# A change to a kernel

A Trainium2 kernel in Tile for eight cores. Each change is traced through the code before it is run; then its result is given, and at the end why.

## The inputs

From the reference program:

~~~python
kernel_name = 'mk_seq_preln_d1_jaxref_r4_a30834'
~~~

The reference program's inputs, by name, type and shape, before any split over the cores:

~~~text
L0_attn_x: bfloat16 [8, 512, 256]
L0_attn_w_aq: bfloat16 [256, 8, 128]
L0_attn_w_ak: bfloat16 [256, 8, 128]
L0_attn_w_av: bfloat16 [256, 8, 128]
L0_attn_w_ao: bfloat16 [8, 128, 256]
L0_ffn_centroids: bfloat16 [8, 256]
L0_ffn_ln_g: bfloat16 [8, 256]
L0_ffn_ln_b: bfloat16 [8, 256]
L0_ffn_w1: bfloat16 [8, 1024, 256]
L0_ffn_b1: bfloat16 [8, 1024]
L0_ffn_w2: bfloat16 [8, 256, 1024]
L0_ffn_b2: bfloat16 [8, 256]
~~~

## The kernel

This version passes the check below.

~~~python
import numpy as np
import ml_dtypes
import concourse.bass as bass
from concourse import mybir
from concourse.masks import make_identity
from concourse.replica_groups import get_cc_xor_peer_info
A = mybir.AluOpType
AF = mybir.ActivationFunctionType
AX = mybir.AxisListType
BF = mybir.dt.bfloat16
F32 = mybir.dt.float32
U32 = mybir.dt.uint32
I16 = mybir.dt.int16
I32 = mybir.dt.int32
ET = mybir.EngineType
PSUM = bass.MemoryType.PSUM
CORES = ("core_a", "core_b", "hbm")
T, D, H, DH, E, F = 512, 256, 8, 128, 8, 1024
NT = T // 128
CAP = 112
EPS = 1e-5
QK_LIMIT = float((60 * DH) ** 2)
def input_shard_spec():
    return {
        "L0_attn_x": (CORES, None, None),
        "L0_ffn_w1": (CORES, None, None),
        "L0_ffn_w2": (CORES, None, None),
    }
def _rope_tables():
    half = DH // 2
    pos = np.arange(T, dtype=np.float32)
    dims = np.arange(half, dtype=np.float32)
    freqs = np.power(np.float32(10000.0), -dims / np.float32(half)).astype(np.float32)
    ang = freqs[:, None] * pos[None, :]
    cos = np.concatenate([np.cos(ang)] * 2, axis=0)
    sin = np.concatenate([np.sin(ang)] * 2, axis=0)
    return np.stack([cos, sin], axis=1).astype(ml_dtypes.bfloat16)
def kernel(tc, ins, outs):
    nc = tc.nc
    V, S, G, PE = nc.vector, nc.scalar, nc.gpsimd, nc.tensor
    groups = [list(range(8))]
    pid = nc.sync.partition_id()
    rope_dram = nc.inline_tensor(_rope_tables(), name="rope_tables")
    with (
        tc.tile_pool(name="const", bufs=1) as cp,
        tc.tile_pool(name="work", bufs=2) as wp,
        tc.tile_pool(name="psum", bufs=2, space=PSUM) as pp,
    ):
        def big(dtype=F32):
            return pp.tile([128, 2, 512], F32, name="big", tag="big", bufs=2)
        def small_ps(shape, dtype=F32):
            return pp.tile(shape, dtype, name="sm", tag="sm", bufs=4)
        def load(shape, src, name, tag=None, dtype=BF):
            t = cp.tile(shape, dtype, name=name, tag=tag or name)
            nc.sync.dma_start(out=t[:], in_=src)
            return t
        xin = cp.tile([128, NT, D], BF, name="xin")
        xv = ins["L0_attn_x"][0].rearrange("(n p) d -> p n d", p=128)
        for i in range(2):
            nc.sync.dma_start(out=xin[:, 2 * i:2 * i + 2, :], in_=xv[:, 2 * i:2 * i + 2, :])
        w1n = load([128, 8, D], ins["L0_ffn_w1"][0].rearrange("(n p) d -> p n d", p=128), "w1n")
        wq = load([128, 2, H, DH], ins["L0_attn_w_aq"][:, :, :].rearrange("(n p) h d -> p n h d", p=128), "wq")
        wk = load([128, 2, H, DH], ins["L0_attn_w_ak"][:, :, :].rearrange("(n p) h d -> p n h d", p=128), "wk")
        rope = load([128, 2, T], rope_dram[:, :, :], "rope")
        wv = load([128, 2, H, DH], ins["L0_attn_w_av"][:, :, :].rearrange("(n p) h d -> p n h d", p=128), "wv")
        w2n = load([128, 2, F], ins["L0_ffn_w2"][0].rearrange("(n p) f -> p n f", p=128), "w2n")
        WX = D + 16
        rows = cp.tile([8, 3 * D + F], BF, name="rows")
        nc.sync.dma_start(out=rows[:, 0:D], in_=ins["L0_ffn_centroids"][:, :])
        nc.sync.dma_start(out=rows[:, D:2 * D], in_=ins["L0_ffn_ln_g"][:, :])
        nc.sync.dma_start(out=rows[:, 2 * D:3 * D], in_=ins["L0_ffn_ln_b"][:, :])
        nc.sync.dma_start(out=rows[:, 3 * D:3 * D + F], in_=ins["L0_ffn_b1"][:, :])
        wo = cp.tile([128, H, WX], BF, name="wo")
        nc.sync.dma_start(out=wo[:, :, 0:D], in_=ins["L0_attn_w_ao"][:, :, :].rearrange("h d m -> d h m"))
        b2r = load([8, D], ins["L0_ffn_b2"][:, :], "b2r")
        warm = cp.tile([128, 512], BF, name="warm")
        V.memset(warm[:], 0.0)
        ident = cp.tile([128, 128], BF, name="ident")
        make_identity(nc, ident[:])
        ones = cp.tile([128, 128], BF, name="ones")
        V.memset(ones[:], 1.0)
        halves = cp.tile([128, 2], BF, name="halves")
        V.memset(halves[:], 0.0)
        V.memset(halves[0:64, 0:1], 1.0)
        V.memset(halves[64:128, 1:2], 1.0)
        nhalf = cp.tile([128, 4], F32, name="nhalf")
        V.memset(nhalf[:], -0.5)
        eoff = cp.tile([1, E], BF, name="eoff")
        for e in range(E):
            V.memset(eoff[:, e:e + 1], float(e * CAP))
        order = tc.manual_schedule(engines={ET.PE, ET.DVE})
        order.__enter__()
        ps = small_ps([128, 512])
        for i in range(8):
            PE.matmul(ps[:], warm[:, 0:128], warm[:], start=True, stop=True)
        xrT = cp.tile([128, 2, T], BF, name="xrT")
        ps = small_ps([128, 2, T], BF)
        for t in range(NT):
            for d in range(2):
                PE.transpose(ps[:, d, t * 128:(t + 1) * 128], xin[:, t, d * 128:(d + 1) * 128], ident[:])
        S.activation(xrT[:], ps[:], AF.Copy)
        wmine = cp.tile([128, 2, 2048], BF, name="wmine")
        wall = cp.tile([128, 2, E, 2048], BF, name="wall")
        def prep_weights(half):
            for q in range(2):
                ps = small_ps([128, 8, 128], BF)
                for j in range(8):
                    if half == 0:
                        PE.transpose(ps[:, j, :], w1n[:, j, q * 128:(q + 1) * 128], ident[:])
                    else:
                        fb, dh = 4 * q + j // 2, j % 2
                        PE.transpose(ps[:, j, :], w2n[:, dh, fb * 128:(fb + 1) * 128], ident[:])
                dst = wmine[:, half, q * 1024:(q + 1) * 1024].rearrange("p (a b) -> p a b", a=8)
                S.activation(dst, ps[:], AF.Copy)
        xn = cp.tile([128, NT, D], BF, name="xn", tag="t_xn")
        xT = cp.tile([128, 2, T], BF, name="xT")
        wqk = cp.tile([128, 2, 8, 2, 2, 64], BF, name="wqk", tag="wqk")
        psx = small_ps([128, 2, T], BF)
        def split_heads(which, w):
            V.tensor_copy(
                wqk[:, which, :, :, :, :].rearrange("p g c h d -> p g h c d"),
                w[:].rearrange("p m (g h) (c d) -> p (m g) h c d", h=2, c=2),
            )
        if True:
            for i in range(2):
                mv = wp.tile([128, 2, 2], F32, name="mv1", bufs=2)
                for t in range(2):
                    st = wp.tile([128, 6], F32, name="st1", bufs=4)
                    V.bn_stats(st[:], xin[:, 2 * i + t, :])
                    V.bn_aggr(mv[:, t, :], st[:])
                rs = wp.tile([128, 2], F32, name="rs1", bufs=2)
                V.tensor_scalar(rs[:], mv[:, :, 1], EPS, None, A.add)
                G.tensor_tensor(rs[:], rs[:], nhalf[:, 0:2], A.pow)
                if i == 0:
                    mv0, rs0 = mv, rs
            prep_weights(0)
            for i, (mv, rs) in enumerate(((mv0, rs0), (mv, rs))):
                for t in range(2):
                    n = 2 * i + t
                    V.tensor_scalar(xn[:, n, :], xin[:, n, :], mv[:, t, 0:1], rs[:, t:t + 1], A.subtract, A.mult)
                    for d in range(2):
                        PE.transpose(psx[:, d, n * 128:(n + 1) * 128], xn[:, n, d * 128:(d + 1) * 128], ident[:])
            split_heads(0, wq)
            V.tensor_copy(xT[:], psx[:])
            split_heads(1, wk)
        ab = cp.tile([128, 4, 2, 2, T], BF, name="ab", tag="ab")
        raws, sqs, tops = {}, {}, {}
        def project(hp, which):
            ps = big()
            for c in range(2):
                for m in range(2):
                    PE.matmul(
                        ps[:, c, :], wqk[:, which, 4 * m + hp, c, :, :].rearrange("p h d -> p (h d)"), xT[:, m, :],
                        start=(m == 0), stop=(m == 1),
                    )
            raw = wp.tile([128, 2, T], BF, name="raw", bufs=3)
            S.activation(raw[:], ps[:], AF.Copy)
            raws[hp, which] = raw
            sq = wp.tile([128, 2, T], BF, name="sq", bufs=2)
            if hp < 2:
                G.tensor_tensor(sq[:], raw[:], raw[:], A.mult)
            else:
                S.activation(sq[:], ps[:], AF.Square)
            sqs.setdefault(hp, []).append(sq)
        def rotate(hp, which):
            raw = raws[hp, which]
            m1 = wp.tile([128, 2, T], BF, name="m1", bufs=1)
            m2 = wp.tile([128, 2, T], BF, name="m2", bufs=1)
            V.tensor_tensor(m1[:], raw[:], rope[:, 0:1, :].broadcast_to([128, 2, T]), A.mult)
            V.tensor_tensor(m2[:], raw[:], rope[:, 1:2, :].broadcast_to([128, 2, T]), A.mult)
            V.tensor_tensor(ab[:, hp, which, 0, :], m1[:, 0, :], m2[:, 1, :], A.subtract)
            V.tensor_tensor(ab[:, hp, which, 1, :], m1[:, 1, :], m2[:, 0, :], A.add)
        vaug = cp.tile([128, NT, H, DH + 1], BF, name="vaug")
        G.memset(vaug[:, :, :, DH:DH + 1], 1.0)
        def project_v(t):
            ps = big()
            for c in range(2):
                for m in range(2):
                    PE.matmul(
                        ps[:, c, :], xT[:, m, t * 128:(t + 1) * 128], wv[:, m, 4 * c:4 * c + 4, :],
                        start=(m == 0), stop=(m == 1),
                    )
            S.activation(vaug[:, t, :, 0:DH], ps[:].rearrange("p a (b c) -> p (a b) c", b=4), AF.Copy)
        place = {0: (0, 0), 1: (1, 0), 2: (2, 0), 3: (1, 384)}
        onrm = cp.tile([128, NT, H, DH], BF, name="onrm", tag="onrm")
        oT = cp.tile([128, H, T], BF, name="oT")
        pts = {}
        ops = {}
        def scores(hp, n):
            width = (512, 512, 256)[n]
            ps = big()
            for j in (j for j in range(4) if place[j][0] == n):
                o = place[j][1]
                w = (4 - j) * 128
                for c in range(2):
                    for h in range(2):
                        rows_ = slice(h * 64, (h + 1) * 64)
                        PE.matmul(
                            ps[:, h, o:o + w], ab[rows_, hp, 1, c, j * 128:(j + 1) * 128],
                            ab[rows_, hp, 0, c, j * 128:T],
                            start=(c == 0), stop=(c == 1),
                        )
            pt = wp.tile([128, 2, width], BF, name=f"pt{n}")
            S.activation(pt[:], ps[:, :, 0:width], AF.Exp, scale=esc[:, hp:hp + 1])
            for j in (j for j in range(4) if place[j][0] == n):
                o = place[j][1]
                G.affine_select(
                    pt[:, :, o:o + 128], pt[:, :, o:o + 128], [[0, 2], [1, 128]], A.is_ge, 0.0,
                    base=0, channel_multiplier=-1,
                )
            pts[hp, n] = pt
        esc = cp.tile([128, 4], F32, name="esc")
        bps = {}
        def bound(hp, which):
            if which == 0:
                bps[hp] = small_ps([128, 2, NT, 2])
            ps = bps[hp]
            if True:
                for t in range(NT):
                    for c in range(2):
                        PE.matmul(
                            ps[:, which, t, :], sqs[hp][which][:, c, t * 128:(t + 1) * 128], halves[:],
                            start=(c == 0), stop=(c == 1),
                        )
            if which == 0:
                return
            top = wp.tile([128, 2, 2], BF, name="top")
            V.tensor_reduce(top[:], ps[:].rearrange("p w t h -> p w h t"), AX.X, A.max)
            tops[hp] = top
        def bound2(hp):
            pt_ = small_ps([2, 2, 128], BF)
            for which in range(2):
                PE.transpose(pt_[:, which, :], tops[hp][:, which, :], ident[:])
            lim = wp.tile([2, 2], F32, name="lim")
            V.tensor_reduce(lim[:], pt_[:], AX.X, A.max)
            bad = wp.tile([2, 1], BF, name="bad")
            V.tensor_scalar(bad[:], lim[:, 0:1], lim[:, 1:2], QK_LIMIT, A.mult, A.is_gt)
            tops[hp] = bad
        def bound3(hp):
            pc = small_ps([128, 1])
            PE.matmul(pc[:], ones[0:2, :], tops[hp][:], start=True, stop=True)
            V.tensor_scalar(esc[:, hp:hp + 1], pc[:], 0.5, 1.0 / DH, A.is_lt, A.mult)
        def av(hp, i):
            ps = small_ps([128, 2, DH + 1])
            for h in range(2):
                for j in range(i + 1):
                    n, o = place[j]
                    o += (i - j) * 128
                    PE.matmul(
                        ps[:, h, :], pts[hp, n][:, h, o:o + 128], vaug[:, j, 2 * hp + h, :],
                        start=(j == 0), stop=(j == i),
                    )
            ops[hp, i] = ps
        def norm(hp, i):
            ps = ops[hp, i]
            rl = wp.tile([128, 2, 1], F32, name="rl", bufs=4)
            V.reciprocal(rl[:], ps[:, :, DH:DH + 1])
            if True:
                V.tensor_tensor(
                    onrm[:, i, 2 * hp:2 * hp + 2, :], ps[:, :, 0:DH], rl[:].broadcast_to([128, 2, DH]), A.mult
                )
            else:
                for h in range(2):
                    S.activation(onrm[:, i, 2 * hp + h, :], ps[:, h, 0:DH], AF.Copy, scale=rl[:, h, :])
        flips = {}
        def flip(hp, blocks=range(NT)):
            if hp not in flips:
                flips[hp] = small_ps([128, 2, T], BF)
            for h in range(2):
                for i in blocks:
                    PE.transpose(flips[hp][:, h, i * 128:(i + 1) * 128], onrm[:, i, 2 * hp + h, :], ident[:])
            cols = slice(blocks[0] * 128, (blocks[-1] + 1) * 128)
            V.tensor_copy(oT[:, 2 * hp:2 * hp + 2, cols], flips[hp][:, :, cols])
        iota = cp.tile([128, E * CAP], I16, name="iota", tag="w2n")
        G.iota(iota[:], [[1, E * CAP]], base=0, channel_multiplier=0)
        iota8 = cp.tile([128, 1, E], F32, name="iota8")
        G.iota(iota8[:, 0, :], [[1, E]], base=0, channel_multiplier=0, allow_small_or_imprecise_dtypes=True)
        upper = cp.tile([128, 128], BF, name="upper")
        G.affine_select(upper[:], ones[:], [[1, 128]], A.is_gt, 0.0, base=0, channel_multiplier=-1)
        cT = cp.tile([128, 2, 16], BF, name="cT")
        colp = cp.tile([128, 12, 8], F32, name="colp")
        woT = cp.tile([128, 2, H, DH], BF, name="woT", tag="wk")
        chl = wp.tile([8, 2, D], BF, name="chl", bufs=1)
        def centroid_parts():
            cmean = wp.tile([8, 1], F32, name="cmean")
            V.tensor_reduce(cmean[:], rows[:, 0:D], AX.X, A.add)
            V.tensor_scalar(cmean[:], cmean[:], 1.0 / D, None, A.mult)
            cc_ = wp.tile([8, D], F32, name="cc_", bufs=1)
            V.tensor_scalar(cc_[:], rows[:, 0:D], cmean[:], None, A.subtract)
            V.tensor_copy(chl[:, 0, :], cc_[:])
            V.tensor_tensor(chl[:, 1, :], cc_[:], chl[:, 0, :], A.subtract)
        def columns():
            ps = small_ps([128, 16, 8], BF)
            for c in range(4):
                PE.transpose(ps[:, c, :], chl[:, c % 2, (c // 2) * 128:(c // 2 + 1) * 128], ident[0:8, 0:8])
            for c in range(12):
                PE.transpose(ps[:, 4 + c, :], rows[:, D + c * 128:D + (c + 1) * 128], ident[0:8, 0:8])
            V.tensor_copy(cT[:].rearrange("p a (b c) -> p (a b) c", b=2), ps[:, 0:4, :])
            V.tensor_copy(colp[:], ps[:, 4:16, :])
        def flip_wo(m):
            ps = small_ps([128, H, DH], BF)
            for h in range(H):
                PE.transpose(ps[:, h, :], wo[:, h, m * 128:(m + 1) * 128], ident[:])
            V.tensor_copy(woT[:, m, :, :], ps[:])
        def project_centroids():
            ps = small_ps([128, H, 8])
            for h in range(H):
                for k in range(4):
                    m, part = k // 2, k % 2
                    PE.matmul(
                        ps[:, h, :], woT[:, m, h, :], cT[:, m, part * 8:(part + 1) * 8], start=(k == 0), stop=(k == 3)
                    )
            V.tensor_copy(wo[:, :, D:D + 8], ps[:])
            V.tensor_tensor(wo[:, :, D + 8:D + 16], ps[:], wo[:, :, D:D + 8], A.subtract)
        def send_weights():
            with tc.collective(replica_groups=groups, shared_outs=[wall[:]], sems=2) as cc:
                incs = [
                    cc.remote_dma_broadcast_einops(
                        wall[:, half, :, :], wmine[:, half, :], remote_sem=cc.sems[half], repeat="R p f -> S p R f"
                    )
                    for half in range(2)
                ]
                for half in range(2):
                    cc.wait_inc(cc.sems[half], incs[half], acquire=[wall[:, half, :, :]])
        def avn(hp, i):
            av(hp, i)
            norm(hp, i)
        order.__exit__(None, None, None)
        project(0, 0)
        project(0, 1)
        rotate(0, 0)
        project_v(0)
        project_v(1)
        bound(0, 0)
        bound(0, 1)
        rotate(0, 1)
        project(1, 0)
        bound2(0)
        project(1, 1)
        bound3(0)
        project_v(2)
        project_v(3)
        rotate(1, 0)
        bound(1, 0)
        bound(1, 1)
        scores(0, 0)
        prep_weights(1)
        send_weights()
        rotate(1, 1)
        scores(0, 1)
        bound2(1)
        project(2, 0)
        scores(0, 2)
        project(2, 1)
        bound3(1)
        bound(2, 0)
        avn(0, 0)
        avn(0, 1)
        rotate(2, 0)
        scores(1, 0)
        bound(2, 1)
        avn(0, 2)
        avn(0, 3)
        rotate(2, 1)
        scores(1, 1)
        bound2(2)
        project(3, 0)
        scores(1, 2)
        flip(0)
        bound3(2)
        project(3, 1)
        avn(1, 0)
        avn(1, 1)
        bound(3, 0)
        rotate(3, 0)
        scores(2, 0)
        avn(1, 2)
        bound(3, 1)
        avn(1, 3)
        scores(2, 1)
        rotate(3, 1)
        flip_wo(0)
        bound2(3)
        scores(2, 2)
        flip(1)
        centroid_parts()
        bound3(3)
        avn(2, 0)
        avn(2, 1)
        scores(3, 0)
        avn(2, 2)
        flip_wo(1)
        scores(3, 1)
        avn(2, 3)
        columns()
        scores(3, 2)
        flip(2)
        project_centroids()
        zn = cp.tile([128, NT, D], BF, name="zn", tag="t_xn")
        base = cp.tile([128, NT, D], F32, name="base", tag="wq")
        onehot = cp.tile([128, NT, E], BF, name="onehot")
        mx = cp.tile([128, NT, 8], F32, name="mx")
        mi = cp.tile([128, NT, 8], U32, name="mi")
        slot = cp.tile([128, NT, 1], F32, name="slot")
        rs2 = cp.tile([128, NT, 2], F32, name="rs2")
        mvs = cp.tile([128, NT, 2], F32, name="mvs")
        pm = cp.tile([128, NT, E * CAP], BF, name="pm", tag="wqk")
        x2 = [big(), big()]
        def x2_ps(t):
            return x2[t // 2][:, t % 2, :]
        def out_proj(t, heads):
            for h in heads:
                PE.matmul(
                    x2_ps(t)[:, 0:WX], oT[:, h, t * 128:(t + 1) * 128], wo[:, h, :], start=(h == 0), stop=(h == H - 1)
                )
            if heads[0] == 0:
                for m in range(2):
                    PE.matmul(
                        x2_ps(t)[:, D:WX], xrT[:, m, t * 128:(t + 1) * 128], cT[:, m, :], start=False, stop=False,
                    )
                PE.matmul(x2_ps(t)[:, 0:D], ident[:], xin[:, t, :], start=False, stop=False)
        poss = {}
        def choose(t):
            ps = x2_ps(t)
            aff = wp.tile([128, 8], F32, name="aff")
            V.tensor_reduce(aff[:], ps[:, D:WX].rearrange("p (x e) -> p e x", x=2), AX.X, A.add)
            V.max(mx[:, t, :], aff[:])
            V.max_index(mi[:, t, :], mx[:, t, :], aff[:])
            idx = wp.tile([128, 1], F32, name="idx")
            V.tensor_copy(idx[:], mi[:, t, 0:1])
            V.tensor_scalar(onehot[:, t, :], iota8[:, 0, :], idx[:], None, A.is_equal)
            pp_ = small_ps([128, E])
            PE.matmul(pp_[:], ones[0:1, :], eoff[:], start=True, stop=False)
            for u in range(t):
                PE.matmul(pp_[:], ones[:], onehot[:, u, :], start=False, stop=False)
            PE.matmul(pp_[:], upper[:], onehot[:, t, :], start=False, stop=True)
            poss[t] = pp_
        def stats(t):
            ps = x2_ps(t)
            mv = mvs[:, t, :]
            st = wp.tile([128, 6], F32, name="st2", bufs=4)
            V.bn_stats(st[:], ps[:, 0:D])
            V.bn_aggr(mv, st[:])
            r2 = rs2[:, t, :]
            V.tensor_scalar(r2[:, 0:1], mv[:, 1:2], EPS, None, A.add)
            V.tensor_scalar(r2[:, 1:2], mv[:, 1:2], 1.0 + EPS, EPS * EPS, A.mult, A.add)
            G.tensor_tensor(r2, r2, nhalf[:, 0:2], A.pow)
        def place_tokens(t):
            junk = wp.tile([128, E], F32, name="junk")
            V.tensor_tensor(junk[:], poss[t][:], onehot[:, t, :], A.mult)
            V.tensor_reduce(slot[:, t, :], junk[:], AX.X, A.add)
            V.tensor_scalar(pm[:, t, :], iota[:], slot[:, t, :], None, A.is_equal)
        def normalise(t):
            ps = x2_ps(t)
            r2 = rs2[:, t, :]
            nb = wp.tile([128, 2], F32, name="nb", bufs=4)
            V.tensor_scalar(nb[:], r2, mvs[:, t, 0:1], -1.0, A.mult, A.mult)
            S.activation(zn[:, t, :], ps[:, 0:D], AF.Identity, scale=r2[:, 1:2], bias=nb[:, 1:2])
            sc = wp.tile([128, 1], F32, name="sc", bufs=4)
            V.tensor_scalar(sc[:], r2[:, 0:1], 1.0, None, A.add)
            S.activation(base[:, t, :], ps[:, 0:D], AF.Identity, scale=sc[:], bias=nb[:, 0:1])
        HS = 4 * CAP
        def gather(ps, half, d, ts):
            for t in ts:
                PE.matmul(
                    ps[:, 0:HS], zn[:, t, d * 128:(d + 1) * 128], pm[:, t, half * HS:(half + 1) * HS],
                    start=(t == 0), stop=(t == NT - 1),
                )
        first, last = list(range(H - 2)), [H - 2, H - 1]
        avn(3, 0)
        avn(3, 1)
        avn(3, 2)
        avn(3, 3)
        out_proj(0, first)
        flip(3, [0])
        out_proj(1, first)
        flip(3, [1])
        out_proj(0, last)
        flip(3, [2])
        out_proj(2, first)
        out_proj(1, last)
        flip(3, [3])
        out_proj(3, first)
        out_proj(2, last)
        out_proj(3, last)
        for t in range(NT):
            choose(t)
            if t > 0:
                place_tokens(t - 1)
            stats(t)
            if t > 0:
                normalise(t - 1)
        place_tokens(NT - 1)
        normalise(NT - 1)
        gp = [small_ps([128, 512]) for d in range(2)]
        for d in range(2):
            gather(gp[d], 0, d, range(3))
        xs = cp.tile([128, 2, E, CAP], BF, name="xs", tag="w1n")
        def gathered(ps, half, d):
            for e4 in range(4):
                e = half * 4 + e4
                src = ps[:, e4 * CAP:(e4 + 1) * CAP]
                if d == 0:
                    S.activation(
                        xs[:, d, e, :], src, AF.Identity, scale=colp[:, d, e:e + 1], bias=colp[:, 2 + d, e:e + 1]
                    )
                else:
                    V.tensor_scalar(
                        xs[:, d, e, :], src, colp[:, d, e:e + 1], colp[:, 2 + d, e:e + 1], A.mult, A.add
                    )
        for d in range(2):
            gather(gp[d], 0, d, [3])
            gathered(gp[d], 0, d)
        gb = big()
        for d in range(2):
            gather(gb[:, d, :], 1, d, range(NT))
            gathered(gb[:, d, :], 1, d)
        alpha = cp.tile([128, NT, 1], F32, name="alpha")
        def gate():
            V.scalar_tensor_tensor(alpha[:], mx[:, :, 0:1], -1.0, rs2[:, :, 0:1], A.mult, A.mult)
            V.tensor_scalar(alpha[:], alpha[:], 80.0, None, A.min)
            S.activation(alpha[:], alpha[:], AF.Exp)
            V.tensor_scalar(alpha[:], alpha[:], 1.0, None, A.add)
            V.reciprocal(alpha[:], alpha[:])
        gate()
        pc = small_ps([1, E])
        for t in range(NT):
            PE.matmul(pc[:], ones[:, 0:1], onehot[:, t, :], start=(t == 0), stop=(t == NT - 1))
        checks = cp.tile([1, 4], F32, name="checks")
        redo = cp.tile([1, 1], I32, name="redo")
        V.tensor_reduce(checks[:, 0:1], pc[:], AX.X, A.max)
        V.tensor_reduce(checks[:, 1:2], esc[0:1, :], AX.X, A.min)
        V.tensor_scalar(checks[:, 2:3], checks[:, 0:1], CAP + 0.5, None, A.is_gt)
        V.tensor_scalar(checks[:, 3:4], checks[:, 1:2], 0.5 / DH, None, A.is_lt)
        V.tensor_tensor(redo[:], checks[:, 2:3], checks[:, 3:4], A.max)
        again = nc.values_load(
            redo[0:1, 0:1], engines=[ET.PE, ET.DVE, ET.Activation, ET.Pool], min_val=0, max_val=1
        )
        pmT = cp.tile([128, E, T], BF, name="pmT", tag="onrm")
        ohT = cp.tile([8, T], BF, name="ohT")
        def flip_onehot():
            ps = small_ps([8, T], BF)
            for t in range(NT):
                PE.transpose(ps[:, t * 128:(t + 1) * 128], onehot[:, t, :], ident[:])
            V.tensor_copy(ohT[:], ps[:])
        def transpose_pm(e2):
            ps = small_ps([128, 2, T], BF)
            for e_ in range(2):
                e = 2 * e2 + e_
                for t in range(NT):
                    PE.transpose(ps[0:CAP, e_, t * 128:(t + 1) * 128], pm[:, t, e * CAP:(e + 1) * CAP], ident[:])
            V.tensor_copy(pmT[0:CAP, 2 * e2:2 * e2 + 2, :], ps[0:CAP, :, :])
        ysb = cp.tile([128, E, D], BF, name="ysb", tag="wv")
        comb = [small_ps([128, 2, D]) for i in range(2)]
        def cview(t):
            return comb[t // 2][:, t % 2, :]
        def expert(e):
            ps = big()
            hps = ps[:].rearrange("p a (b c) -> p (a b) c", b=4)
            for fb in range(8):
                for d in range(2):
                    PE.matmul(
                        hps[:, fb, 0:CAP], wall[:, 0, e, d * 1024 + fb * 128:d * 1024 + (fb + 1) * 128], xs[:, d, e, :],
                        start=(d == 0), stop=(d == 1),
                    )
            hid = wp.tile([128, 8, CAP], BF, name="hid", tag="pt0")
            for fb in range(8):
                b1c = colp[:, 4 + fb, e:e + 1]
                if fb % 2 == 0:
                    S.activation(hid[:, fb, :], hps[:, fb, 0:CAP], AF.Relu, bias=b1c)
                else:
                    V.tensor_scalar(hid[:, fb, :], hps[:, fb, 0:CAP], b1c, 0.0, A.add, A.max)
            return hid
        def expert2(e, hid):
            ps = small_ps([128, D])
            for fb in range(8):
                PE.matmul(
                    ps[0:CAP, :], hid[:, fb, :], wall[:, 1, e, fb * 256:(fb + 1) * 256], start=(fb == 0), stop=(fb == 7)
                )
            if e % 2 == 0:
                V.tensor_copy(ysb[0:CAP, e, :], ps[0:CAP, :])
            else:
                S.activation(ysb[0:CAP, e, :], ps[0:CAP, :], AF.Copy)
        def combine(e):
            for t in range(NT):
                PE.matmul(
                    cview(t), pmT[0:CAP, e, t * 128:(t + 1) * 128], ysb[0:CAP, e, :],
                    start=False, stop=(e == E - 1 and t % 2 == 1),
                )
        hid = expert(0)
        flip_onehot()
        for t in range(NT):
            PE.matmul(cview(t), ohT[:, t * 128:(t + 1) * 128], b2r[:], start=(t % 2 == 0), stop=False)
        for e in range(E):
            nxt = expert(e + 1) if e + 1 < E else None
            if e < 4:
                transpose_pm(e)
            expert2(e, hid)
            hid = nxt
            if e > 0:
                combine(e - 1)
        combine(E - 1)
        outb = cp.tile([128, NT, D], BF, name="outb", tag="rope")
        for t in range(NT):
            V.scalar_tensor_tensor(outb[:, t, :], cview(t), alpha[:, t, :], base[:, t, :], A.mult, A.add)
        def exact():
            on2 = cp.tile([128, NT, H, DH], BF, name="on2", tag="onrm")
            for h in range(H):
                hp, rows_ = h // 2, slice((h % 2) * 64, (h % 2 + 1) * 64)
                for i in range(NT):
                    w = (i + 1) * 128
                    ps = small_ps([128, T])
                    for c in range(2):
                        PE.matmul(
                            ps[:, 0:w], ab[rows_, hp, 0, c, i * 128:w], ab[rows_, hp, 1, c, 0:w],
                            start=(c == 0), stop=(c == 1),
                        )
                    sc = wp.tile([128, T], F32, name="sc_", tag="m1", bufs=1)
                    V.tensor_copy(sc[:, 0:w], ps[:, 0:w])
                    G.affine_select(
                        sc[:, i * 128:w], sc[:, i * 128:w], [[-1, 128]], A.is_ge, -1e30, base=0, channel_multiplier=1
                    )
                    top = wp.tile([128, 1], F32, name="top2")
                    V.tensor_reduce(top[:], sc[:, 0:w], AX.X, A.max)
                    V.tensor_scalar(top[:], top[:], -1.0 / DH, None, A.mult)
                    pr = wp.tile([128, T], BF, name="pr_", tag="m2", bufs=1)
                    S.activation(pr[:, 0:w], sc[:, 0:w], AF.Exp, scale=1.0 / DH, bias=top[:])
                    pt_ = small_ps([128, NT, 128], BF)
                    for j in range(i + 1):
                        PE.transpose(pt_[:, j, :], pr[:, j * 128:(j + 1) * 128], ident[:])
                    prT = wp.tile([128, NT, 128], BF, name="prT", tag="raw", bufs=3)
                    V.tensor_copy(prT[:, 0:i + 1, :], pt_[:, 0:i + 1, :])
                    po = small_ps([128, DH + 1])
                    for j in range(i + 1):
                        PE.matmul(po[:], prT[:, j, :], vaug[:, j, h, :], start=(j == 0), stop=(j == i))
                    rl = wp.tile([128, 1], F32, name="rl2")
                    V.reciprocal(rl[:], po[:, DH:DH + 1])
                    V.tensor_scalar(on2[:, i, h, :], po[:, 0:DH], rl[:], None, A.mult)
                pt_ = small_ps([128, T], BF)
                for i in range(NT):
                    PE.transpose(pt_[:, i * 128:(i + 1) * 128], on2[:, i, h, :], ident[:])
                V.tensor_copy(oT[:, h, :], pt_[:])
            x2[:] = [big(), big()]
            for t in range(NT):
                out_proj(t, range(H))
                choose(t)
                stats(t)
                normalise(t)
            gate()
            flip_onehot()
            pick = wp.tile([128, NT, E], F32, name="pick")
            V.tensor_copy(pick[:], onehot[:])
            acc = cp.tile([128, NT, D], F32, name="acc", tag="w1n")
            for t in range(NT):
                ps = small_ps([128, D])
                PE.matmul(ps[:], ohT[:, t * 128:(t + 1) * 128], b2r[:], start=True, stop=True)
                V.tensor_copy(acc[:, t, :], ps[:])
            for d in range(2):
                pt_ = small_ps([128, T], BF)
                for t in range(NT):
                    PE.transpose(pt_[:, t * 128:(t + 1) * 128], zn[:, t, d * 128:(d + 1) * 128], ident[:])
                V.tensor_copy(xT[:, d, :], pt_[:])
            for e in range(E):
                xe = wp.tile([128, 2, T], BF, name="xe", tag="raw", bufs=3)
                for d in range(2):
                    V.tensor_scalar(
                        xe[:, d, :], xT[:, d, :], colp[:, d, e:e + 1], colp[:, 2 + d, e:e + 1], A.mult, A.add
                    )
                he = cp.tile([128, 8, T], BF, name="he", tag="wqk")
                for fb in range(8):
                    ps = small_ps([128, T])
                    for d in range(2):
                        PE.matmul(
                            ps[:], wall[:, 0, e, d * 1024 + fb * 128:d * 1024 + (fb + 1) * 128], xe[:, d, :],
                            start=(d == 0), stop=(d == 1),
                        )
                    S.activation(he[:, fb, :], ps[:], AF.Relu, bias=colp[:, 4 + fb, e:e + 1])
                for t in range(NT):
                    ps = small_ps([128, D])
                    for fb in range(8):
                        PE.matmul(
                            ps[:], he[:, fb, t * 128:(t + 1) * 128], wall[:, 1, e, fb * 256:(fb + 1) * 256],
                            start=(fb == 0), stop=(fb == 7),
                        )
                    V.scalar_tensor_tensor(acc[:, t, :], ps[:], pick[:, t, e:e + 1], acc[:, t, :], A.mult, A.add)
            for t in range(NT):
                V.scalar_tensor_tensor(outb[:, t, :], acc[:, t, :], alpha[:, t, :], base[:, t, :], A.mult, A.add)
        every = cp.tile([128, 8, NT, D], BF, name="every")
        with tc.collective(replica_groups=groups, shared_outs=[every[:]], sems=4) as cc:
            with tc.If(again > 0):
                exact()
            for arm in tc.SwitchCoreId([ET.Pool], n=128):
                rank = arm.logical % 8
                home = arm.logical - rank
                if rank > 0:
                    peer = get_cc_xor_peer_info(arm.logical, rank, node_id_4=arm.node_id_4)
                    for t in range(NT):
                        cc.remote_dma(
                            every[:, rank, t, :], outb[:, t, :], remote_sem=cc.sems[t],
                            pid=peer.peer_pid, routing_id=peer.peer_routing_id, dma_engine_mask=peer.peer_dma_mask,
                        )
                else:
                    cc.wait_entry_barrier(synchronizes=[every[:]])
                    for t in range(NT):
                        total = sum(
                            bin(get_cc_xor_peer_info(home + r, r, node_id_4=arm.node_id_4).peer_dma_mask).count("1")
                            for r in range(1, 8)
                        )
                        cc.wait_inc(cc.sems[t], total, acquire=[every[:, :, t, :]])
        ov = outs[0][:, :, :].rearrange("r (n p) d -> p r n d", p=128)
        with tc.If(pid == 0):
            for t in range(NT):
                nc.sync.dma_start(out=ov[:, 0, t, :], in_=outb[:, t, :])
            for t in range(NT):
                nc.sync.dma_start(out=ov[:, 1:8, t, :], in_=every[:, 1:8, t, :])
~~~

## The check

Each version is built for the chip and then run in the instruction-level simulator with its race detector on. The run must end, and the outputs must be finite and agree with the reference within bounds. A version can fail by a data race, a semaphore race, a deadlock, NaN or inf, wrong values, a read of memory that it has not written, or a refusal by the build. The simulator fills memory that was never written with NaN and refuses most reads of bytes that still belong to an earlier tile. Tile gives a tile its slot at its first write; tiles of one tag take their slots in the order in which the code first writes them, while other ready work may be reordered; a deadlock over slots is found when the kernel is built.

## Change 1, to the kernel above

~~~diff
--- before.py
+++ after.py
@@ -49,7 +49,10 @@
         def big(dtype=F32):
             return pp.tile([128, 2, 512], F32, name="big", tag="big", bufs=2)
         def small_ps(shape, dtype=F32):
+            if small_tag[0] == "big":
+                return pp.tile(shape, dtype, name="sm", tag="big", bufs=2)
             return pp.tile(shape, dtype, name="sm", tag="sm", bufs=4)
+        small_tag = ["sm"]
         def load(shape, src, name, tag=None, dtype=BF):
             t = cp.tile(shape, dtype, name=name, tag=tag or name)
             nc.sync.dma_start(out=t[:], in_=src)
@@ -601,8 +604,6 @@
                 combine(e - 1)
         combine(E - 1)
         outb = cp.tile([128, NT, D], BF, name="outb", tag="rope")
-        for t in range(NT):
-            V.scalar_tensor_tensor(outb[:, t, :], cview(t), alpha[:, t, :], base[:, t, :], A.mult, A.add)
         def exact():
             on2 = cp.tile([128, NT, H, DH], BF, name="on2", tag="onrm")
             for h in range(H):
@@ -640,8 +641,9 @@
                 for i in range(NT):
                     PE.transpose(pt_[:, i * 128:(i + 1) * 128], on2[:, i, h, :], ident[:])
                 V.tensor_copy(oT[:, h, :], pt_[:])
-            x2[:] = [big(), big()]
             for t in range(NT):
+                if t % 2 == 0:
+                    x2[t // 2] = big()
                 out_proj(t, range(H))
                 choose(t)
                 stats(t)
@@ -684,11 +686,15 @@
                         )
                     V.scalar_tensor_tensor(acc[:, t, :], ps[:], pick[:, t, e:e + 1], acc[:, t, :], A.mult, A.add)
             for t in range(NT):
-                V.scalar_tensor_tensor(outb[:, t, :], acc[:, t, :], alpha[:, t, :], base[:, t, :], A.mult, A.add)
+                V.scalar_tensor_tensor(base[:, t, :], acc[:, t, :], alpha[:, t, :], base[:, t, :], A.mult, A.add)
+            V.memset(alpha[:], 0.0)
         every = cp.tile([128, 8, NT, D], BF, name="every")
         with tc.collective(replica_groups=groups, shared_outs=[every[:]], sems=4) as cc:
             with tc.If(again > 0):
+                small_tag[0] = "big"
                 exact()
+            for t in range(NT):
+                V.scalar_tensor_tensor(outb[:, t, :], cview(t), alpha[:, t, :], base[:, t, :], A.mult, A.add)
             for arm in tc.SwitchCoreId([ET.Pool], n=128):
                 rank = arm.logical % 8
                 home = arm.logical - rank
~~~

### Trace

1. The hunks in order.
- `small_ps` gains a branch: with `small_tag[0] == "big"`, the tile takes PSUM tag `big` (bufs=2) instead of `sm` (bufs=4). `small_tag = ["sm"]` is added.
- The final loop `outb = cview(t) * alpha + base` is removed from its place before `exact`.
- In `exact`, `x2[:] = [big(), big()]` becomes `x2[t // 2] = big()` at t = 0 and t = 2.
- At the end of `exact`, the result goes into `base` instead of `outb`, and `V.memset(alpha[:], 0.0)` is added.
- In the collective, `small_tag[0] = "big"` is set before `exact()`. The final `outb` loop runs after the If and before `SwitchCoreId`.

2. Name and shape of the new branch. `small_tag` is bound after `def small_ps` but before the first call (`ps = small_ps([128, 512])`), so the closure resolves. It is set to "big" just before `exact` is traced, and no `small_ps` call follows the If. Every helper that `exact` calls (`choose`, `flip_onehot`) asks through the same function and so gets tag `big` there. `stats`, `normalise`, `gate` and `out_proj` allocate no PSUM tile of their own.
The `big` slot is 2*512*4 = 4096 bytes, two banks. The largest redirected tile is `[128, NT, 128]` BF or `[128, T]` F32, at most 2048 bytes. The pool stays at 2*2 + 4*1 = 8 banks. This closes space.

3. Why the tag moves: `comb` is two `sm` tiles, and its last read is now after the If. Does anything in the If ask for an `sm` slot that `comb` holds? By step 2, nothing there does. Before the If, `transpose_pm` and `expert2` share the other two `sm` slots, as they did while `comb` was accumulating, because `comb` was already live until `combine(E - 1)`. No `sm` tile is first written after that. No cycle over `sm` arises.

4. Slots of `big` inside `exact`, attention part. On entry, the last `expert(7)` tile is released by its Relu reads. For h=0, i=0: `ps` takes slot 0 and is released by `V.tensor_copy(sc...)`. `pt_` takes slot 1 and is released by the copy to `prT`. `po` takes slot 0 and is released by the `on2` write. The next `ps` takes slot 1.
A middle trip (h=3, i=2) goes the same way, with more matmuls per tile. At the end of each h, `pt_` `[128, T]` takes one slot and is read into `oT`. Each tile's readers depend only on that tile and on SBUF, never on a later PSUM tile. Two slots suffice.

5. Slots in the t loop. Could `x2[0]`, `x2[1]` and the `pp_` tiles need three slots at once?
- t=0: `x2[0]` takes slot A, then `pp_` of `choose(0)` takes B.
- t=1: `out_proj(1)` writes bank 1 of A. The next `pp_` needs a slot. B is free once the matmuls of `choose(0)` end, since `poss[0]` is read only by `place_tokens`, which `exact` does not call.
- t=2: `x2[1]` takes B after `pp_` of t=1 ends, or A after `normalise(1)`. `pp_` of t=2 needs the other slot, which frees after `choose(1)`, `stats(1)` and `normalise(1)` have read `x2[0]`. Those are earlier in code and need nothing from t=2.
- t=3: `pp_` reuses the slot of t=2.
With the old line, both `x2` tiles would have held both slots while `choose(0)` asked for a third; the new placement avoids that. No deadlock.

6. Has any read of `x2` gone to the wrong tile? `x2_ps(t)` indexes `x2[t // 2]`: at t=0,1 that is the first new tile, and at t=2,3 the second. The list element is replaced before `out_proj(t, ...)`. The old tiles are not read again. Each half of a `big` tile is its own 2 KiB bank, and `start=(h == 0)` clears only that bank. As the Trainium skill's page on PSUM states, first_mm clears the bank containing the output, so t=1 does not disturb t=0.

7. Remaining `exact` PSUM. The `acc` loop uses one tile per t, read by `tensor_copy`. The zn transposes use one tile per d. The expert loop uses one per fb, read on ScalarE, and one per t, read by the `acc` update. None overlaps more than two by necessity.
Cross-engine access is per tile, and two live tiles share no bank. `comb` sits in `sm` banks, untouched by `exact`, so its sums and bits survive.

8. The other operands of the moved loop: are `alpha` and `base` intact at the read? With `again == 0`, `alpha` comes from the main `gate()` and `base` from `normalise`. `base` has tag `wq` and `alpha` its own tag. `exact` allocates tags `onrm`, `m1`, `m2`, `raw`, `wqk`, `w1n` and own names, not `wq`, `rope` or `alpha`. So `outb` gets the same value as before.
`outb` reuses tag `rope`; the last read of `rope` is `rotate(3, 1)`, far earlier.

9. The taken arm. `base = acc * alpha + base` runs for all four t, with output and `in1` the same elements in F32, then `memset(alpha, 0)`. The memset's write after the reads is on VectorE and tracked through the tile. After the If, `outb = comb * 0 + base = base`.
Could `comb` be inf or NaN and poison the product? An overflowing capacity gives slots that land in the next expert's columns, or nowhere past 896, all finite. A failed bound sets `esc` to 0, so `Exp` of 0 times a finite score gives 1; normalisation by the row sum is finite. `alpha` is clamped at exponent 80. `ysb` and `pmT` are written for all 0:CAP rows. Hence `comb` is finite and 0 times it is 0.

10. Legality. The moved instruction has one PSUM tensor (`cview(t)`), a pointer scalar and an SBUF tensor, writing BF to SBUF. The PSUM page allows at most one PSUM tensor input, so it is legal. `base` as output is F32 in SBUF, and `alpha` is memset at its own dtype.

11. Ordering to the consumers. Writers of `outb` are now only the four VectorE instructions after the If. `cc.remote_dma(every[:, rank, t, :], outb[:, t, :], ...)` on Pool and the final `dma_start(... in_=outb[:, t, :])` read it through the tile, so the dependency exists on each. In the old code a conditional write in the If was the last one; now the last write is unconditional, which is simpler. PE's `combine` to VectorE's read crosses the If but is a tile dependency as well. The counts `total` and `cc.sems[t]` are untouched, as is `wait_entry_barrier`. No semaphore changes.

12. Builder rules on plain VectorE instructions inside the `tc.collective` block are not printed; the old block already held compute inside its If, so nothing printed forbids it.

13. Weighing. No fault was found. The riskiest new access is the read of `comb` after the If; `return pp.tile(shape, dtype, name="sm", tag="big", bufs=2)` keeps every tile of `exact` out of its slots, and the per-pair `x2[t // 2] = big()` keeps two `big` slots enough. The forecast is that the version passes; the remaining doubt is the builder's handling of a PSUM tile live across the conditional block.

Verdict before the run: it passes the check (chance of passing: 88 in 100).

### Result

The version passed the check.

## Why change 1 passed

A near version deadlocked:

~~~text
concourse.bass_interp.DeadlockException: Deadlock detected!
Tile sm_1537 (needed by I-1535, BassTileConditionalBlock from kernel.py::689) is waiting for a slot of tag 'sm' (without tag= or offset=, a tile's tag is its name) of pool 'psum' (bufs=4); only 2 of that tag's slots are held (by sm_1159, sm_1160), but this control-flow block can't start until as many are free as its body uses.
If the tiles on a line above must be live at the same time, raise bufs= for their tag or give some of them another tag.
Core 0, ins I-3176, InstTensorScalarPtr from kernel.py::692 deadlocked waiting for instruction I-3175, InstMemset from kernel.py::686 to complete in instruction I-3176
[cut]
~~~

From that version to this one:

~~~diff
--- before.py
+++ after.py
@@ -50,5 +50,8 @@
             return pp.tile([128, 2, 512], F32, name="big", tag="big", bufs=2)
         def small_ps(shape, dtype=F32):
+            if small_tag[0] == "big":
+                return pp.tile(shape, dtype, name="sm", tag="big", bufs=2)
             return pp.tile(shape, dtype, name="sm", tag="sm", bufs=4)
+        small_tag = ["sm"]
         def load(shape, src, name, tag=None, dtype=BF):
             t = cp.tile(shape, dtype, name=name, tag=tag or name)
@@ -639,6 +642,7 @@
                     PE.transpose(pt_[:, i * 128:(i + 1) * 128], on2[:, i, h, :], ident[:])
                 V.tensor_copy(oT[:, h, :], pt_[:])
-            x2[:] = [big(), big()]
             for t in range(NT):
+                if t % 2 == 0:
+                    x2[t // 2] = big()
                 out_proj(t, range(H))
                 choose(t)
@@ -688,4 +692,5 @@
         with tc.collective(replica_groups=groups, shared_outs=[every[:]], sems=4) as cc:
             with tc.If(again > 0):
+                small_tag[0] = "big"
                 exact()
             for t in range(NT):
~~~

The easiest place to break was `comb`, two `sm` PSUM tiles whose last read, `cview(t)` in the `outb` loop, now follows `with tc.If(again > 0):`.

The near version shows the failure. Its block, "needed by I-1535, BassTileConditionalBlock", waits for tag `sm`. The message states the rule: a control-flow block "can't start until as many are free as its body uses". Two of the four slots are held by sm_1159 and sm_1160, likely the two `comb` tiles. The TensorScalarPtr I-3176, likely the first moved `outb` instruction, waits for the Memset I-3175, likely `V.memset(alpha[:], 0.0)` inside the block. So the block waits for the `comb` reader, and the reader waits for the block.

In this version `small_tag[0] = "big"` makes every `small_ps` in `exact()` use tag `big`, so the body needs no `sm` slot. Both `big` slots can be free at entry: the last `expert` tile is read before the If, and the old `x2` tiles are finished in `normalise`. Inside, as step 5 traces, `x2[0]` is released once `choose(1)`, `stats(1)` and `normalise(1)` have read it, and they need nothing from t=2, which leaves a slot for `pp_` in `choose`. Keeping `x2[:] = [big(), big()]` under the redirected tag should have left the same slot (not run): Tile gives a tile its slot at its first write, and `x2[1]` is first written by `out_proj` at t=2, after the `pp_` tiles of t=0 and t=1. In the original kernel `comb` was read before the If, so its slots were free by then.

On a chip. No chip run of this version is shown, and a pass in the simulator leaves that open.

The trace in hindsight. The forecast was right. Step 3 decided it, by finding that nothing in the If asks for an `sm` slot; steps 4 and 5 closed the two `big` slots, on entry and in the t loop. One sentence of step 5 is false: with the old line, `x2[1]` would not have held a slot while `choose(0)` asked for one, because a tile takes its slot at its first write and `x2[1]` is first written at t=2. The slot order it traces for the new line stands. The trace did not state the rule that a block waits at its start for all the slots its body uses; the message supplies it, and step 4's remark on the released `expert(7)` tile happens to meet it. The result settles step 12's open point on VectorE instructions in the collective block and step 13's doubt about a PSUM tile live across the If. No output shown says whether the run took the `exact` arm, so step 9's finite `comb` rests on reading the code.

To carry over. When a read of a PSUM tile is moved past a Tile If, check that the slots it still holds, plus those the If body uses of the same tag, fit in `bufs`, because the block waits for its slots before it starts. If the body is moved to another tag, recount that tag's live tiles inside the body too.
